# A change to a kernel

A Trainium2 kernel in raw Bass. Each change is traced through the code before it is run; then its result is given, and at the end why.

## The inputs

The reference program's inputs, by name, type and shape:

~~~text
x: float32 [16, 1024, 512]
ctx_768: float32 [16, 64, 384]
L0_xattn_Wq: float32 [512, 512]
L0_xattn_Wk: float32 [384, 512]
L0_xattn_Wv: float32 [384, 512]
L0_xattn_Wo: float32 [512, 512]
L0_xattn_bo: float32 [512]
L0_ffn_gate_w: bfloat16 [32, 512]
L0_ffn_bias: float32 [32]
L0_ffn_W1: bfloat16 [32, 512, 256]
L0_ffn_W3: bfloat16 [32, 512, 256]
L0_ffn_W2: bfloat16 [32, 256, 512]
L0_ffn_sw1: bfloat16 [256, 512]
L0_ffn_sw3: bfloat16 [256, 512]
L0_ffn_sw2: bfloat16 [512, 256]
~~~

## The kernel

This version passes the check below. Parts that the changes do not touch are left out, as marked.

~~~python
# ... lines 1 to 3 stand in the diff
F32 = mybir.dt.float32
F32R = mybir.dt.float32r
F16 = mybir.dt.float16
BF16 = mybir.dt.bfloat16
I32 = mybir.dt.int32
U32 = mybir.dt.uint32
ALU = mybir.AluOpType
ACT = mybir.ActivationFunctionType
AX = mybir.AxisListType
P = 128
B, S, D = 16, 1024, 512
SKV, DC = 64, 384
H, DH = 8, 64
KD, KC = D // P, DC // P
PAIRS = H // 2
E, TOP, CAP, I = 32, 4, 512, 256
TOKENS = B * S
TILES = TOKENS // P
GROUPS = TILES // 4
TPB = S // P
SLOTS = E * CAP
KI = I // P
ROW = D + E
PAD = CAP
EPS = 1e-5
# ... lines 29 to 42 stand in the diff
    return t if 0 <= t < TILES else None
# ... lines 44 to 49 left out
def roots_at(n):
    k = (n - ROOTS) // 2
    return k if (n - ROOTS) % 2 == 0 and 0 <= k < TILES // 2 + LATER else None
# ... lines 53 to 55 left out
def kv_job(n):
    for bp in range(PAIRB):
        for q in range(2):
# ... lines 59 to 64 stand in the diff
    if count > 0:
        eng.wait_ge(sem, count)
def build(nc, x, xT, ctxT, wqT, wk, wv, wo, bo, gateT, bias, w1, w3, w2, sw1T, sw3T, sw2T, out):
# ... lines 68 to 70 left out
def tokens_and_experts(nc, x, xT, ctxT, wqT, wk, wv, wo, bo, gateT, bias, w1, w3, w2, sw1T, sw3T, sw2T, out, x2aug, table):
    stack = ExitStack()
    with stack:
        ident = stack.enter_context(nc.sbuf_tensor("ident", [P, P], F32))
        memory = ExitStack()
        def sb(name, shape, dt):
            return memory.enter_context(nc.sbuf_tensor(name, shape, dt))
        def pb(name):
            return memory.enter_context(nc.psum_tensor(name, [P, 512], F32))
        def sem(name):
            return stack.enter_context(nc.semaphore(name))
        wqc = sb("wqc", [P, PAIRS, D], F32)
        wo_sb = sb("wo_sb", [P, PAIRS, D], F32)
        kbd = sb("kbd", [P, 2, PAIRS, P], F32)
        vbd = sb("vbd", [P, 2, PAIRS, P], F32)
        wk_sb = sb("wk_sb", [P, KC, H * DH], F32)
# ... lines 87 to 100 stand in the diff
        bo_parts = sb("bo_parts", [SKV, D], F32R)
        ctx_sb = sb("ctx_sb", [P, KC, 2, SKV], F32)
        xr = sb("xr", [P, 4 * XRING, D], F32)
        up_sb = sb("up_sb", [P, KD, 2 * I], BF16)
        down_sb = sb("down_sb", [P, KI, D], F32R)
        head0 = sb("head0", [SKV, P], F32R)
        gate_sb = sb("gate_sb", [P, KD, E], BF16)
# ... lines 108 to 114 stand in the diff
        rsum = sb("rsum", [P, H], F32)
        st1 = sb("st1", [P, 4, 6], F32)
        mv = sb("mv", [P, 2, 2, 2, 2], F32)
        nt = sb("nt", [P, 2, 4], F32)
# ... lines 119 to 124 stand in the diff
        best = sb("best", [P, 4, 8], F32)
        taken = sb("taken", [P, 4, E + TOP], F32)
        member = sb("member", [P, 4, E], BF16)
        before = sb("before", [P, E], BF16)
# ... lines 129 to 132 left out
        over = sb("over", [P, 4, E], F32)
# ... lines 134 to 138 left out
        tok = sb("tok", [P, TILES], I32)
        slot = sb("slot", [P, 2, 4, TOP], I32)
# ... lines 141 to 147 stand in the diff
        kv_ps = PREP_ps[:, :].rearrange("p (q b j) -> p q b j", q=PAIRS, b=2)
        wk_loaded, wv_loaded, wo_loaded, wq_loaded = sem("wk_loaded"), sem("wv_loaded"), sem("wo_loaded"), sem("wq_loaded")
        bo_loaded, ffn_loaded, down_loaded, fill_stored = sem("bo_loaded"), sem("ffn_loaded"), sem("down_loaded"), sem("fill_stored")
        zero_set, fill_set, const_set, ident_set = sem("zero_set"), sem("fill_set"), sem("const_set"), sem("ident_set")
# ... lines 152 to 154 left out
        fill = xr[:, 10, 0:SLOTS // P].bitcast(I32)
        down_raw = xr[:, 11, :].bitcast(BF16).rearrange("p (c d) -> p c d", c=KI)
        bo_raw = xr[0:33, 12, :]
        mean_q = xr[:, 13, 0:PAIRS]
        x_loaded = [[sem(f"x_loaded{g}_{k}") for k in range(2)] for g in range(XRING)]
        xt_loaded = sem("xt_loaded")
        ctx_loaded = sem("ctx_loaded")
        out_stored = [[sem(f"out_stored{g}_{k}") for k in range(2)] for g in range(XRING)]
        x2_stored = [sem(f"x2_stored{g}") for g in range(2)]
# ... lines 164 to 177 stand in the diff
        g_done, u_done = sem("g_done"), sem("u_done")
        g_free, u_free = sem("g_free"), sem("u_free")
        th_done, ht_hi, ht_lo = sem("th_done"), sem("ht_hi"), sem("ht_lo")
        lexp_done, lexp_plus, score_done, biased_done = sem("lexp_done"), sem("lexp_plus"), sem("score_done"), sem("biased_done")
# ... lines 182 to 184 left out
        over_done, placed, spread, slots_ready = sem("over_done"), sem("placed"), sem("spread"), sem("slots_ready")
# ... lines 186 to 191 left out
        def prep_bank(b, j):
            if b:
                return PREP_ps
            return (PREP_ps, U_ps, G_ps, O_ps, U_ps, G_ps, O_ps, U_ps)[j]
# ... lines 196 to 198 left out
        def x_tile(t):
            return xr[:, t % (4 * XRING), :]
# ... lines 201 to 203 left out
        with nc.Block() as block:
            @block.sync
            def _(sp):
# ... lines 207 to 209 left out
                def load_tokens(g, k):
# ... lines 211 to 215 left out
                    if g == 3 and k == 0:
                        sp.wait_ge(bo_ready, 1)
# ... lines 218 to 226 stand in the diff
                    sp.dma_start(wqc[:, :, :], wqT.rearrange("(c p) d -> p c d", p=P)).then_inc(wq_loaded, 16)
                    for r in (0, 32):
                        sp.dma_start(bo_raw[r:r + 1], bo.rearrange("(a d) -> a d", a=1)).then_inc(bo_loaded, 16)
# ... lines 230 to 247 left out
                def step(n):
# ... lines 249 to 261 left out
                    g = group_at(n, W_STORE)
# ... lines 263 to 268 stand in the diff
                        sp.dma_start(x2_tiles[t][:, 0:D], x2[:, t % 2, :]).then_inc(x2_stored[t % 2], 16)
                        g, i = t // 4, t % 4
                        after(sp, u_done, g * 4 - 6)
                        for n_lo, part, turned in ((x2_hi, x2_h, x2t_h), (x2_lo, x2_l, x2t_l)):
                            sp.wait_ge(n_lo, t + 1)
                            sp.dma_start_transpose(turned[:, g % 2, :, i * P:(i + 1) * P], part[:, :]).then_inc(x2_turned, 16)
                    t = at(n, XT_LOAD)
# ... lines 276 to 282 stand in the diff
                for n in range(STEPS):
# ... lines 284 to 288 left out
            def _(pe):
                def scores(t):
                    b = t // TPB
                    if t % TPB == 0:
                        pe.wait_ge(prep_hi, b * 8 + 4)
# ... lines 294 to 305 stand in the diff
                def mix(t):
                    b = t // TPB
# ... lines 308 to 320 stand in the diff
                def logits(t):
# ... lines 322 to 344 left out
                def down_tile(bank, i):
                    m = 0
                    for c in range(KI):
                        for part in (ht_h, ht_l):
                            last = pe.matmul(bank[:, :], part[:, c, i * P:(i + 1) * P], down_sb[:, c, :],
                                             start=(m == 0), stop=(m == 2 * KI - 1))
# ... lines 351 to 356 stand in the diff
                    pe.matmul(rank_ps, earlier[:, :], member[:, :, :], start=True, stop=False)
# ... lines 358 to 364 stand in the diff
                def kv(n, bp, q):
                    w = (wk_sb, wv_sb)[q]
                    pe.wait_ge(ctx_loaded, bp * 32 + 32)
                    if bp == 0:
# ... lines 369 to 376 left out
                def prep_chunk(b, j):
# ... lines 378 to 388 left out
                    else:
                        p = j - KD
                        if b == 0 and p == 0:
                            pe.wait_ge(wo_loaded, 16)
                            pe.wait_ge(bo_ready, 1)
                            pe.wait_ge(head_set, 2)
                        last = pe.matmul(bank[:, :], vbd[:, b % 2, p, :], wo_sb[:, p, :], start=True, stop=(p > 0))
# ... lines 396 to 426 stand in the diff
                            after(pe, g_free, g * 4 + c)
# ... lines 428 to 447 left out
                    t = at(n, MIX)
                    if t is not None:
                        mix(t)
# ... lines 451 to 458 stand in the diff
                pe.wait_ge(u_free, GROUPS * 4)
                experts_tensor(pe)
            @block.scalar
            def _(act):
                def step(n):
                    if n == 2:
                        act.wait_ge(bo_loaded, 32)
                        act.wait_ge(head_set, 1)
                        act.activation(bo_parts[0:1, :], bo_raw[0:1], ACT.Copy).then_inc(bo_hi_set, 1)
                        act.activation(bo_parts[32:33, :], bo_raw[32:33], ACT.Copy).then_inc(bo_hi_set, 1)
# ... lines 469 to 484 stand in the diff
                        act.wait_ge(scaled, q + 1)
                        after(act, x2_lo, t - 1)
                        after(act, x2_stored[t % 2], t // 2 * 16)
                        act.activation(x2[:, t % 2, :], x_tile(t), ACT.Identity,
                                       bias=nb2[:, q % 2, t % 2:t % 2 + 1],
                                       scale=rs[:, (q + LATER) % 2, 1, t % 2:t % 2 + 1]).then_inc(x2_done, 1)
                        act.wait_ge(x2_done, t + 1)
                        after(act, x2_turned, t * 32)
                        act.activation(x2_h[:, :], x2[:, t % 2, :], ACT.Copy).then_inc(x2_hi, 1)
                    t = at(n, XT_SPLIT)
# ... lines 495 to 525 stand in the diff
                            last = act.activation(dst[r, :, :, h * SKV:(h + 1) * SKV],
                                                  kv_ps[r].rearrange("p q b j -> p b q j"), ACT.Copy, scale=scale)
                        last.then_inc(kv_read, 1)
# ... lines 529 to 541 left out
                act.wait_ge(xt_lo, TILES)
                for r in range(2):
                    act.wait_ge(x2_stored[r], TILES // 2 * 16)
                    act.wait_ge(w_stored[r], GROUPS // 2 * 16)
# ... lines 546 to 551 stand in the diff
                def file(t, first, end):
                    if t is None:
                        return
                    g, i = t // 4, t % 4
# ... lines 556 to 562 stand in the diff
                        pool.indirect_dma_start(
                            table, bass.IndirectOffsetOnAxis(ap=slot[:, g % 2, i, q:q + 1], axis=0),
                            tok[:, t:t + 1], None, bounds_check=SLOTS - 1, oob_is_err=False).then_inc(scattered[g % 2], 16)
                def step(n):
                    for c in range(2):
                        g = group_at(n, FFN_UP + c + 1)
                        if g is not None:
# ... lines 570 to 572 left out
                            pool.tensor_tensor(ht_l[:, c, :], hid[:, :], ht_h[:, c, :].bitcast(F32),
                                               ALU.subtract).then_inc(ht_lo, 1)
                    file(at(n, TABLE), 0, 2)
# ... lines 576 to 583 stand in the diff
                    if t is not None:
                        pool.wait_ge(rsum_done, t + 1)
                        pool.tensor_tensor(prob[:, t % 2, :, :], prob[:, t % 2, :, :],
                                           rsum[:, :].unsqueeze(2).to_broadcast([P, H, SKV]), ALU.mult).then_inc(prob_done, 1)
# ... lines 588 to 592 left out
                pool.affine_select(out=ident[:, :], in_=ident[:, :], compare_op=ALU.not_equal, fill=1.0,
                                   base=0, pattern=[[-1, P]], channel_multiplier=1).then_inc(ident_set, 1)
                pool.iota(fill.rearrange("p (e c) -> p e c", e=E), [[0, E], [1, CAP // P]], base=TOKENS,
                          channel_multiplier=CAP // P).then_inc(fill_set, 1)
                pool.memset(earlier[:, :], 0.0).then_inc(const_set, 1)
                pool.wait_ge(const_set, 1)
# ... lines 599 to 608 stand in the diff
                    step(n)
                for r in range(2):
                    pool.wait_ge(scattered[r], GROUPS // 2 * 256)
                pool.wait_ge(o_done, TILES)
# ... lines 613 to 620 left out
            def _(dve):
                def roots(n, k):
                    m = roots_at(n)
                    if m is None:
                        return
                    r, later = m % 2, m - LATER
                    half, whole = nt[:, 1, :], nt[:, 0, :]
                    y = rs[:, r].rearrange("p w i -> p (w i)")
                    if k == 0:
                        if m < TILES // 2:
                            dve.wait_ge(agg1, 2 * m + 2)
                            after(dve, exp_done, 2 * m - 2)
                        if later >= 0:
                            dve.wait_ge(agg2, 2 * later + 2)
                            after(dve, x2_done, 2 * later - 2)
# ... lines 636 to 656 stand in the diff
                        dve.wait_ge(x_loaded[g % XRING][t % 4 // 2], (g // XRING) * 16 + 16)
                    after(dve, agg1, t - 3)
                    dve.bn_stats(st1[:, t % 4, :], x_tile(t)).then_inc(bn1, 1)
# ... lines 660 to 676 left out
                def hidden(g, c):
                    dve.wait_ge(u_done, g * 4 + c + 1)
                    dve.wait_ge(g_free, g * 4 + c + 1)
                    dve.tensor_tensor(hid[:, :], hid[:, :], U_ps[:, :], ALU.mult).then_inc(u_free, 1)
                def residual(g, j, bank, done, free):
# ... lines 682 to 690 stand in the diff
                    dve.reciprocal(score[:, :, :], lexp[:, :, :]).then_inc(score_done, 1)
# ... lines 692 to 728 left out
                def weigh_ops(g, k):
# ... lines 730 to 740 left out
                    else:
                        after(dve, w_stored[g % 2], (g // 2) * 16)
                        dve.tensor_tensor(wfull[:, g % 2], wm[:, :, :], wr[:, :].unsqueeze(2).to_broadcast([P, 4, E]),
# ... lines 744 to 750 stand in the diff
                                      ALU.is_ge).then_inc(over_done, 1)
                def slot_rank(g):
                    dve.wait_ge(over_done, g + 1)
                    dve.scalar_tensor_tensor(place[:, :, :], over[:, :, :], -SKIP, rank_ps, ALU.mult,
# ... lines 755 to 762 stand in the diff
                    dve.sem_inc(passed, 1)
                    for i in range(4):
                        dve.max(slot_f[:, i, :], over[:, i, :]).then_inc(spread, 1)
                def slot_list(g):
                    dve.wait_ge(spread, g * 4 + 4)
                    after(dve, scattered[g % 2], (g // 2) * 256)
                    dve.tensor_scalar(slot[:, g % 2, :, :], slot_f[:, :, 0:TOP], -1.0, TOPSLOT, ALU.mult,
                                      ALU.add).then_inc(slots_ready, 1)
                def step(n):
# ... lines 772 to 796 stand in the diff
                    if slots is not None:
                        slot_spread(slots)
                    if s4 is not None:
# ... lines 800 to 839 stand in the diff
                        dve.wait_ge(sum_done, s8 + 1)
                        after(dve, prob_done, s8)
                        dve.reciprocal(rsum[:, :], sums[:, :]).then_inc(rsum_done, 1)
                    if s10 is not None:
# ... lines 844 to 865 stand in the diff
# ... lines 866 to 889 left out
                for c in range(PAIRS):
                    dve.tensor_scalar(wqc[:, c, :], wqc[:, c, :], mean_q[:, c:c + 1], None,
# ... lines 892 to 897 stand in the diff
                    step(n)
                dve.wait_ge(u_done, GROUPS * 4)
                dve.wait_ge(o_done, TILES)
# ... lines 901 to 910 left out
TURNED = 3
# ... lines 912 to 915 left out
def experts(nc, stack, ident, w1, w3, w2, out, x2aug, table):
    def sb(name, shape, dt):
        return stack.enter_context(nc.sbuf_tensor(name, shape, dt))
    def pb(name):
        return stack.enter_context(nc.psum_tensor(name, [P, 512], F32))
    def sem(name):
        return stack.enter_context(nc.semaphore(f"experts_{name}"))
# ... lines 923 to 932 left out
    the = sb("the", [P, 2, CAP], F32)
# ... lines 934 to 1171 left out
~~~

## The check

Each version is built for the chip and then run in the instruction-level simulator with its race detector on. The run must end, and the outputs must be finite and agree with the reference within bounds. A version can fail by a data race, a semaphore race, a deadlock, NaN or inf, wrong values, a read of memory that it has not written, or a refusal by the build. The simulator fills memory that was never written with NaN and refuses most reads of bytes that still belong to an earlier tile.

## Change 1, to the kernel above

~~~diff
--- before.py
+++ after.py
@@ -1,3 +1,4 @@
+import math
 from contextlib import ExitStack
 import concourse.bass as bass
 from concourse import mybir
@@ -29,14 +30,18 @@
 SKIP = float(1 << 20)
 TOPSLOT = float(1 << 22)
 ABSENT, TAKEN = -3.0e38, 3.0e38
-MAGIC = 1597463007.0
+LN2 = math.log(2.0)
+GUESS_SCALE, GUESS_BIAS = -0.5 * LN2 / 2.0 ** 23, 0.5 * LN2 * (127.0 - 0.0435)
+CENTRE = 1.0 + 1.7e-4
+EXPONENT = 0x7F800000
+P_SCALE, M_TOP = 2.0 ** 12, 2.0 ** 14
 XRING = 5
 PAIRB = B // 2
 X_LOAD, LN1_STATS, ROOTS, XT_LOAD, XT_SPLIT, SCORES, MIX, X1 = 2, 4, 6, 6, 7, 8, 9, 10
 X2, LOGITS, FFN_UP, FFN_DOWN = 13, 14, 17, 19
 ROUTE, MEMBERS, SLOTS_AT, WEIGHTS, OUT, W_STORE, TABLE = 17, 18, 19, 20, 20, 21, 20
 STEPS = TILES - 4 + TABLE + 4
-NEWTON = 12
+NEWTON = 7
 LATER = 3
 def at(n, lag):
     t = n - lag
@@ -59,6 +64,11 @@
             if n == max(16 * bp - 1, 0) + 4 * q:
                 return bp, q
     return None, None
+def bound_job(n):
+    for bp in range(PAIRB):
+        if n == max(16 * bp - 1, 0) + 4 + (bp > 0):
+            return bp
+    return None
 def kv_jobs_until(n):
     return sum(kv_job(m)[0] is not None for m in range(n + 1))
 def after(eng, sem, count):
@@ -87,14 +97,16 @@
         wv_sb = sb("wv_sb", [P, KC, H * DH], F32)
         a_h = sb("a_h", [P, 2, KD, D], F32R)
         a_l = sb("a_l", [P, 2, KD, D], F32R)
-        m_h = sb("m_h", [P, 2, PAIRS, D], F32R)
-        m_l = sb("m_l", [P, 2, PAIRS, D], F32R)
+        m_h = sb("m_h", [P, 2, PAIRS, D], F16)
+        m_l = sb("m_l", [P, 2, PAIRS, D], F16)
         prob = sb("prob", [P, 2, H, SKV], F32)
-        pt_h = sb("pt_h", [P, PAIRS * P], F32R)
-        pt_l = sb("pt_l", [P, PAIRS * P], F32R)
-        xt = sb("xt", [P, KD, P], F32)
+        p_h = sb("p_h", [P, D], F16)
+        p_l = sb("p_l", [P, D], F16)
+        pt_h = sb("pt_h", [P, 2, PAIRS, P], F16)
+        pt_l = sb("pt_l", [P, 2, PAIRS, P], F16)
+        xt = sb("xt", [P, 2, KD, P], F32)
         xt_h = sb("xt_h", [P, 2, KD, P], F32R)
-        xt_l = sb("xt_l", [P, KD, P], F32R)
+        xt_l = sb("xt_l", [P, 2, KD, P], F32R)
         x2 = sb("x2", [P, 2, D], F32)
         x2_h = sb("x2_h", [P, D], F16)
         x2_l = sb("x2_l", [P, D], F16)
@@ -108,7 +120,7 @@
         bias_sb = sb("bias_sb", [P, E], F32)
         earlier = sb("earlier", [P, P], BF16)
         ones = sb("ones", [P, P], BF16)
-        first_slot = sb("first_slot", [1, E], BF16)
+        first_slot = sb("first_slot", [2, E], BF16)
         end_slot = sb("end_slot", [P, E], F32)
         top_s = sb("top_s", [P, H], F32)
         sums = sb("sums", [P, H], F32)
@@ -119,6 +131,15 @@
         rs = sb("rs", [P, 2, 2, 2], F32)
         st2 = sb("st2", [P, 4, 6], F32)
         nb2 = sb("nb2", [P, 2, 2], F32)
+        guess_bias = sb("guess_bias", [P, 1], F32)
+        ones_f = sb("ones_f", [P, P], F32)
+        wo_max = sb("wo_max", [P, 1], F32)
+        bo_max = sb("bo_max", [P, 1], F32)
+        v_max = sb("v_max", [P, 1], F32)
+        bound = sb("bound", [P, 1], F32)
+        power = sb("power", [P, 2], F32)
+        m_scale = sb("m_scale", [P, 2], F32)
+        o_scale = sb("o_scale", [P, 2], F32)
         lexp = sb("lexp", [P, 4, E], F32)
         score = sb("score", [P, 4, E], F32)
         biased = sb("biased", [P, 4, E + TOP], F32)
@@ -141,7 +162,7 @@
         slot_f = sb("slot_f", [P, 4, 8], F32)
         wfull = sb("wfull", [P, 2, 4, E], F32)
         place = taken[:, :, 0:E]
-        S_ps, TP_ps, O_ps, TX_ps = pb("S_ps"), pb("TP_ps"), pb("O_ps"), pb("TX_ps")
+        S_ps, O_ps, BOUND_ps = [pb("S_ps0"), pb("S_ps1")], pb("O_ps"), pb("BOUND_ps")
         PREP_ps, R_ps, G_ps, U_ps = pb("PREP_ps"), pb("R_ps"), pb("G_ps"), pb("U_ps")
         logit_ps = R_ps[:, 0:4 * E].rearrange("p (i e) -> p i e", i=4)
         rank_ps = R_ps[:, 4 * E:8 * E].rearrange("p (i e) -> p i e", i=4)
@@ -164,14 +185,16 @@
         w_stored = [sem(f"w_stored{g}") for g in range(2)]
         scattered = [sem(f"scattered{g}") for g in range(2)]
         xt_hi, xt_lo = sem("xt_hi"), sem("xt_lo")
-        scores_done, probs_t_done, o_done = sem("scores_done"), sem("probs_t_done"), sem("o_done")
+        scores_done, p_turned, o_done = sem("scores_done"), sem("p_turned"), sem("o_done")
         x2_turned, logits_done = sem("x2_turned"), sem("logits_done")
         max_done, below_done, sum_done, rsum_done = sem("max_done"), sem("below_done"), sem("sum_done"), sem("rsum_done")
-        exp_done, pt_hi, x2_done, x2_hi = sem("exp_done"), sem("pt_hi"), sem("x2_done"), sem("x2_hi")
+        exp_done, p_hi, x2_done, x2_hi = sem("exp_done"), sem("p_hi"), sem("x2_done"), sem("x2_hi")
         prob_done = sem("prob_done")
-        pt_lo, x1_done, x2_lo = sem("pt_lo"), sem("x1_done"), sem("x2_lo")
+        p_lo, x1_done, x2_lo = sem("p_lo"), sem("x1_done"), sem("x2_lo")
         bn1, agg1, bn2, agg2 = sem("bn1"), sem("agg1"), sem("bn2"), sem("agg2")
-        mv_set, root = sem("mv_set"), sem("root")
+        mv_set, root, guessed = sem("mv_set"), sem("root"), sem("guessed")
+        maxima, v_max_done, bound_set, bound_done, scale_step = (sem("maxima"), sem("v_max_done"), sem("bound_set"),
+                                                                 sem("bound_done"), sem("scale_step"))
         scaled = sem("scaled")
         kv_done, kv_read = sem("kv_done"), sem("kv_read")
         prep_done, prep_hi, prep_lo = sem("prep_done"), sem("prep_hi"), sem("prep_lo")
@@ -218,9 +241,9 @@
                         sp.wait_ge(wq_ready, PAIRS)
                     sp.dma_start(x_pair(g, k), x_pairs[2 * g + k]).then_inc(x_loaded[r][k], 16)
                 def load_turned(t):
-                    after(sp, xt_hi, t)
-                    after(sp, xt_lo, t)
-                    sp.dma_start(xt[:, :, :], xT[t]).then_inc(xt_loaded, 16)
+                    after(sp, xt_hi, t - 1)
+                    after(sp, xt_lo, t - 1)
+                    sp.dma_start(xt[:, t % 2, :, :], xT[t]).then_inc(xt_loaded, 16)
                 def set_up():
                     load_context(0)
                     sp.dma_start(wk_sb[:, :, :], wk.rearrange("(c p) d -> p c d", p=P)).then_inc(wk_loaded, 16)
@@ -263,6 +286,12 @@
                     if g is not None:
                         sp.wait_ge(w_ready, g + 1)
                         sp.dma_start(w_groups[g][:, :, D:ROW], wfull[:, g % 2]).then_inc(w_stored[g % 2], 16)
+                    t = at(n, MIX)
+                    if t is not None:
+                        after(sp, o_done, t - 1)
+                        for split, part, turned in ((p_hi, p_h, pt_h), (p_lo, p_l, pt_l)):
+                            sp.wait_ge(split, t + 1)
+                            sp.dma_start_transpose(turned[:, t % 2, :, :], part[:, :]).then_inc(p_turned, 16)
                     t = at(n, X2)
                     if t is not None:
                         sp.wait_ge(x2_done, t + 1)
@@ -276,7 +305,7 @@
                     if t:
                         load_turned(t)
                     for e in range(4):
-                        if n == TILES + 1 + 2 * e:
+                        if n == TILES + 8 + 2 * e:
                             sp.wait_ge(prep_done, B * 8)
                             load_weights(sp, e)
                 set_up()
@@ -294,12 +323,12 @@
                         pe.wait_ge(prep_lo, b * 8 + 4)
                     pe.wait_ge(xt_hi, t + 1)
                     pe.wait_ge(xt_lo, t + 1)
-                    after(pe, exp_done, t)
+                    after(pe, exp_done, t - 1)
                     m = 0
-                    high = xt_h[:, t % 2, :, :]
+                    high, low = xt_h[:, t % 2, :, :], xt_l[:, t % 2, :, :]
                     for kc in range(KD):
-                        for left, right in ((high, a_h), (high, a_l), (xt_l, a_h)):
-                            last = pe.matmul(S_ps[:, :], left[:, kc, :], right[:, b % 2, kc, :],
+                        for left, right in ((high, a_h), (high, a_l), (low, a_h)):
+                            last = pe.matmul(S_ps[t % 2][:, :], left[:, kc, :], right[:, b % 2, kc, :],
                                              start=(m == 0), stop=(m == 3 * KD - 1))
                             m += 1
                     last.then_inc(scores_done, 1)
@@ -308,13 +337,12 @@
                     if t % TPB == 0:
                         pe.wait_ge(prep_hi, b * 8 + 8)
                         pe.wait_ge(prep_lo, b * 8 + 8)
-                    pe.wait_ge(pt_hi, t + 1)
-                    pe.wait_ge(pt_lo, t + 1)
+                    pe.wait_ge(p_turned, t * 32 + 32)
                     after(pe, x1_done, t)
                     m = 0
                     for p in range(PAIRS):
                         for left, right in ((pt_h, m_h), (pt_h, m_l), (pt_l, m_h)):
-                            last = pe.matmul(O_ps[:, :], left[:, p * P:(p + 1) * P], right[:, b % 2, p, :],
+                            last = pe.matmul(O_ps[:, :], left[:, t % 2, p, :], right[:, b % 2, p, :],
                                              start=(m == 0), stop=(m == 3 * PAIRS - 1))
                             m += 1
                     last.then_inc(o_done, 1)
@@ -351,6 +379,8 @@
                             m += 1
                     return last
                 def rank(g):
+                    if g == 0:
+                        pe.wait_ge(const_set, 9)
                     pe.wait_ge(member_done, g + 1)
                     after(pe, counted, 2 * g)
                     after(pe, rank_read, g)
@@ -358,7 +388,7 @@
                     for i in range(3):
                         pe.matmul(rank_ps[:, i + 1:4, :], ones[:, :],
                                   member[:, i:i + 1, :].to_broadcast([P, 3 - i, E]), start=False, stop=False)
-                    pe.matmul(rank_ps, ones[0:1, :], first_slot[:, :].unsqueeze(1).to_broadcast([1, 4, E]),
+                    pe.matmul(rank_ps, ones[0:2, :], first_slot[:, :].unsqueeze(1).to_broadcast([2, 4, E]),
                               start=False, stop=False)
                     pe.matmul(rank_ps, ones[:, :], before[:, :].unsqueeze(1).to_broadcast([P, 4, E]),
                               start=False, stop=True).then_inc(rank_done, 1)
@@ -396,31 +426,25 @@
                         if p == 0:
                             last = pe.matmul(bank[:, :], head0[:, :], bo_parts[:, :], start=False, stop=True)
                     last.then_inc(prep_done, 1)
-                def turn_probs(t):
-                    if t == 0:
-                        pe.wait_ge(ident_set, 2)
-                        pe.wait_ge(const_set, 5)
-                    pe.wait_ge(prob_done, t + 1)
-                    after(pe, pt_hi, t)
-                    after(pe, pt_lo, t)
-                    for p in range(PAIRS):
-                        last = pe.transpose(TP_ps[:, p * P:(p + 1) * P],
-                                            prob[:, t % 2, 2 * p:2 * p + 2, :].rearrange("p h j -> p (h j)"),
-                                            ident[:, :])
-                    last.then_inc(probs_t_done, 1)
+                def bound_sum(bp):
+                    if bp == 0:
+                        pe.wait_ge(const_set, 9)
+                    pe.wait_ge(bound_set, bp + 1)
+                    after(pe, scale_step, bp * 5)
+                    pe.matmul(BOUND_ps[:, 0:1], ones_f[:, :], bound[:, :], start=True, stop=True).then_inc(bound_done, 1)
                 def step(n):
                     t = at(n, SCORES)
                     if t is not None:
                         scores(t)
-                    t = at(n, MIX)
-                    if t is not None:
-                        turn_probs(t)
                     t = at(n, LOGITS)
                     if t is not None:
                         logits(t)
                     bp, q = kv_job(n)
                     if bp is not None:
                         kv(n, bp, q)
+                    bp = bound_job(n - 1)
+                    if bp is not None:
+                        bound_sum(bp)
                     for c in range(2):
                         g = group_at(n, FFN_UP + c)
                         if g is not None:
@@ -451,8 +475,8 @@
                 for n in range(STEPS):
                     step(n)
                 pe.wait_ge(exp_done, TILES)
-                pe.wait_ge(pt_lo, TILES)
                 pe.wait_ge(x1_done, TILES)
+                pe.wait_ge(scale_step, PAIRB * 5)
                 pe.wait_ge(prep_lo, B * 8)
                 pe.wait_ge(rank_read, GROUPS)
                 pe.wait_ge(g_free, GROUPS * 4)
@@ -469,16 +493,23 @@
                     if n == SCORES + 1:
                         act.wait_ge(down_loaded, 16)
                         act.activation(down_sb[:, :, :], down_raw, ACT.Copy).then_inc(down_ready, 1)
+                    t = at(n, MIX)
+                    if t is not None:
+                        act.wait_ge(prob_done, t + 1)
+                        after(act, p_turned, t * 32)
+                        act.activation(p_h[:, :], prob[:, t % 2, :, :].rearrange("p h j -> p (h j)"), ACT.Copy,
+                                       scale=P_SCALE).then_inc(p_hi, 1)
                     b, j = chunk_at(n, 2)
                     if b is not None:
                         act.wait_ge(prep_done, b * 8 + j + 1)
                         if j < KD:
                             after(act, scores_done, b * TPB - TPB)
-                            dst = a_h[:, b % 2, j, :]
+                            act.activation(a_h[:, b % 2, j, :], prep_bank(b, j)[:, :], ACT.Copy).then_inc(prep_hi, 1)
                         else:
                             after(act, o_done, b * TPB - TPB)
-                            dst = m_h[:, b % 2, j - KD, :]
-                        act.activation(dst, prep_bank(b, j)[:, :], ACT.Copy).then_inc(prep_hi, 1)
+                            act.wait_ge(scale_step, b // 2 * 5 + 4)
+                            act.activation(m_h[:, b % 2, j - KD, :], prep_bank(b, j)[:, :], ACT.Identity,
+                                           scale=m_scale[:, b // 2 % 2:b // 2 % 2 + 1]).then_inc(prep_hi, 1)
                     t = at(n, X2)
                     if t is not None:
                         q = t // 2
@@ -495,31 +526,37 @@
                     if t is not None:
                         act.wait_ge(xt_loaded, t * 16 + 16)
                         after(act, scores_done, t - 1)
-                        act.activation(xt_h[:, t % 2, :, :], xt[:, :, :], ACT.Copy).then_inc(xt_hi, 1)
-                    t = at(n, MIX)
-                    if t is not None:
-                        act.wait_ge(probs_t_done, t + 1)
-                        after(act, o_done, t)
-                        act.activation(pt_h[:, :], TP_ps[:, :], ACT.Copy).then_inc(pt_hi, 1)
+                        act.activation(xt_h[:, t % 2, :, :], xt[:, t % 2, :, :], ACT.Copy).then_inc(xt_hi, 1)
+                    m = roots_at(n)
+                    if m is not None:
+                        if m == 0:
+                            act.wait_ge(const_set, 9)
+                        act.wait_ge(root, m * NEWTON + 1)
+                        act.activation(rs[:, m % 2].rearrange("p w i -> p (w i)"), nt[:, 0, :].bitcast(I32), ACT.Exp,
+                                       bias=guess_bias[:, :], scale=GUESS_SCALE).then_inc(guessed, 1)
                     t = at(n, SCORES)
                     if t is not None:
                         q = t // 2
                         act.wait_ge(below_done, t + 1)
                         act.wait_ge(root, (q + 1) * NEWTON)
-                        after(act, probs_t_done, t - 1)
-                        act.activation(prob[:, t % 2, :, :], S_ps[:, :].rearrange("p (h j) -> p h j", h=H), ACT.Exp,
+                        after(act, p_lo, t - 1)
+                        act.activation(prob[:, t % 2, :, :], S_ps[t % 2][:, :].rearrange("p (h j) -> p h j", h=H), ACT.Exp,
                                        scale=rs[:, q % 2, 0, t % 2:t % 2 + 1]).then_inc(exp_done, 1)
                     g = group_at(n, ROUTE)
                     if g is not None:
                         act.wait_ge(logits_done, g * 4 + 4)
                         after(act, score_done, g)
                         act.activation(lexp[:, :, :], logit_ps, ACT.Exp, scale=-1.0).then_inc(lexp_done, 1)
+                        act.wait_ge(lexp_done, g + 1)
+                        act.activation(lexp[:, :, :], lexp[:, :, :], ACT.Identity, bias=1.0).then_inc(lexp_plus, 1)
                     bp, q = kv_job(n)
                     if bp is not None:
                         if bp == 0:
                             act.wait_ge(zero_set, 3)
                         act.wait_ge(kv_done, bp * 2 + q + 1)
                         after(act, prep_done, bp * 16 - (4 if q == 0 else 0))
+                        if q == 1:
+                            after(act, v_max_done, bp)
                         dst, scale = ((kbd, DH ** -0.5), (vbd, 1.0))[q]
                         for h in range(2):
                             r = slice(h * DH, (h + 1) * DH)
@@ -546,6 +583,7 @@
                 for r in range(XRING):
                     for k in range(2):
                         act.wait_ge(out_stored[r][k], len(range(r, GROUPS, XRING)) * 16)
+                act.wait_ge(ident_set, 2)
                 experts_scalar(act)
             @block.gpsimd
             def _(pool):
@@ -556,7 +594,7 @@
                     if i == 0 and first == 0:
                         if g == 0:
                             pool.wait_ge(fill_stored, (2 * PAD // P + 1) * 16)
-                            pool.wait_ge(const_set, 7)
+                            pool.wait_ge(const_set, 11)
                         pool.wait_ge(slots_ready, g + 1)
                         pool.sem_inc(passed, 1)
                     for q in range(first, end):
@@ -576,8 +614,8 @@
                     t = at(n, XT_SPLIT)
                     if t is not None:
                         pool.wait_ge(xt_hi, t + 1)
-                        after(pool, scores_done, t)
-                        pool.tensor_tensor(xt_l[:, :, :], xt[:, :, :], xt_h[:, t % 2, :, :].bitcast(F32),
+                        after(pool, scores_done, t - 1)
+                        pool.tensor_tensor(xt_l[:, t % 2, :, :], xt[:, t % 2, :, :], xt_h[:, t % 2, :, :].bitcast(F32),
                                            ALU.subtract).then_inc(xt_lo, 1)
                     file(at(n, TABLE), 2, TOP)
                     t = at(n, SCORES)
@@ -599,10 +637,15 @@
                 pool.affine_select(out=earlier[:, :], in_=earlier[:, :], compare_op=ALU.is_ge, fill=1.0,
                                    base=0, pattern=[[-1, P]], channel_multiplier=1).then_inc(const_set, 1)
                 pool.memset(ones[:, :], 1.0).then_inc(const_set, 1)
-                pool.iota(first_slot[:, :], [[CAP, E]], base=0, channel_multiplier=0,
+                pool.memset(first_slot[:, :], -TOPSLOT).then_inc(const_set, 1)
+                pool.wait_ge(const_set, 4)
+                pool.iota(first_slot[0:1, :], [[CAP, E]], base=0, channel_multiplier=0,
                           allow_small_or_imprecise_dtypes=True).then_inc(const_set, 1)
                 pool.memset(before[:, :], 0.0).then_inc(const_set, 1)
-                pool.iota(end_slot[:, :], [[CAP, E]], base=CAP, channel_multiplier=0,
+                pool.memset(guess_bias[:, :], GUESS_BIAS).then_inc(const_set, 1)
+                pool.memset(ones_f[:, :], 1.0).then_inc(const_set, 1)
+                pool.memset(bo_max[:, :], 0.0).then_inc(const_set, 1)
+                pool.iota(end_slot[:, :], [[CAP, E]], base=int(CAP - TOPSLOT), channel_multiplier=0,
                           allow_small_or_imprecise_dtypes=True).then_inc(const_set, 1)
                 pool.iota(tok[:, :], [[P, TILES]], base=0, channel_multiplier=1).then_inc(const_set, 1)
                 for n in range(STEPS):
@@ -636,21 +679,53 @@
                     if k < NEWTON:
                         after(dve, root, m * NEWTON + k)
                     if k == 0:
+                        after(dve, guessed, m)
                         dve.tensor_scalar(whole, mv[:, r, :, :, 1].rearrange("p w i -> p (w i)"), EPS, None, ALU.add).then_inc(root, 1)
-                    elif k == 1:
-                        dve.tensor_scalar(half.bitcast(I32), whole.bitcast(I32), 1, None, ALU.logical_shift_right).then_inc(root, 1)
-                    elif k == 2:
-                        dve.tensor_scalar(y.bitcast(I32), half.bitcast(I32), -1.0, MAGIC, ALU.mult, ALU.add).then_inc(root, 1)
-                    elif k < NEWTON and k % 3 == 0:
+                    elif k < NEWTON and k % 3 == 1:
+                        dve.wait_ge(guessed, m + 1)
                         dve.tensor_tensor(half, y, y, ALU.mult).then_inc(root, 1)
-                    elif k < NEWTON and k % 3 == 1:
-                        dve.scalar_tensor_tensor(half, half, -0.5, whole, ALU.mult, ALU.mult).then_inc(root, 1)
+                    elif k < NEWTON and k % 3 == 2:
+                        dve.scalar_tensor_tensor(half, half, -0.5 * (CENTRE if k < 4 else 1.0), whole, ALU.mult,
+                                                 ALU.mult).then_inc(root, 1)
                     elif k < NEWTON:
-                        dve.scalar_tensor_tensor(y, half, 1.5, y, ALU.add, ALU.mult).then_inc(root, 1)
+                        dve.scalar_tensor_tensor(y, half, 1.5 * (CENTRE if k < 4 else 1.0), y, ALU.add,
+                                                 ALU.mult).then_inc(root, 1)
                     elif later >= 0:
                         dve.wait_ge(root, (m + 1) * NEWTON)
                         dve.scalar_tensor_tensor(nb2[:, later % 2, :], mv[:, r, 1, :, 0], -1.0, rs[:, r, 1, :], ALU.mult,
                                                  ALU.mult).then_inc(scaled, 1)
+                def v_bound(bp):
+                    dve.wait_ge(kv_read, bp * 2 + 2)
+                    after(dve, bound_set, bp)
+                    dve.tensor_reduce(v_max[:, :], vbd[:, :, :, :].rearrange("p b q j -> p (b q j)"), AX.X, ALU.max,
+                                      apply_absolute_value=True).then_inc(v_max_done, 1)
+                    if bp == 0:
+                        dve.wait_ge(const_set, 9)
+                        dve.wait_ge(wo_loaded, 16)
+                        dve.tensor_reduce(wo_max[:, :], wo_sb[:, :, :].rearrange("p q d -> p (q d)"), AX.X, ALU.max,
+                                          apply_absolute_value=True).then_inc(maxima, 1)
+                    dve.wait_ge(v_max_done, bp + 1)
+                    dve.wait_ge(maxima, 2)
+                    after(dve, bound_done, bp)
+                    dve.scalar_tensor_tensor(bound[:, :], v_max[:, :], wo_max[:, :], bo_max[:, :], ALU.mult,
+                                             ALU.add).then_inc(bound_set, 1)
+                def scales(bp):
+                    r, k = slice(bp % 2, bp % 2 + 1), bp * 5
+                    tiles = bp * 2 * TPB
+                    dve.wait_ge(bound_done, bp + 1)
+                    after(dve, prep_hi, (bp - 1) * 16)
+                    after(dve, prep_lo, (bp - 1) * 16)
+                    after(dve, x1_done, tiles - 2 * TPB)
+                    dve.tensor_scalar(power[:, 0:1], BOUND_ps[:, 0:1], 2.0 ** -90, None, ALU.max).then_inc(scale_step, 1)
+                    dve.wait_ge(scale_step, k + 1)
+                    dve.tensor_scalar(power[:, 0:1].bitcast(I32), power[:, 0:1].bitcast(I32), EXPONENT, None,
+                                      ALU.bitwise_and).then_inc(scale_step, 1)
+                    dve.wait_ge(scale_step, k + 2)
+                    dve.reciprocal(power[:, 1:2], power[:, 0:1]).then_inc(scale_step, 1)
+                    dve.wait_ge(scale_step, k + 3)
+                    dve.tensor_scalar(m_scale[:, r], power[:, 1:2], M_TOP, None, ALU.mult).then_inc(scale_step, 1)
+                    dve.tensor_scalar(o_scale[:, r], power[:, 0:1], 1.0 / (M_TOP * P_SCALE), None,
+                                      ALU.mult).then_inc(scale_step, 1)
                 def stats1(t):
                     g = t // 4
                     if t % 2 == 0:
@@ -682,9 +757,6 @@
                     o = x_tile(g * 4 + 2 * j + (1 if bank is U_ps else 0))
                     dve.wait_ge(done, g * 4 + 3 + j)
                     dve.scalar_tensor_tensor(o, bank[:, :], 0.5, o, ALU.mult, ALU.add).then_inc(free, 1)
-                def route_scores(g):
-                    dve.wait_ge(lexp_done, g + 1)
-                    dve.tensor_scalar(lexp[:, :, :], lexp[:, :, :], 1.0, None, ALU.add).then_inc(lexp_plus, 1)
                 def route_sigmoid(g):
                     dve.wait_ge(lexp_plus, g + 1)
                     after(dve, weigh, g * 4)
@@ -744,7 +816,7 @@
                                           ALU.mult).then_inc(w_ready, 1)
                 def slot_over(g):
                     if g == 0:
-                        dve.wait_ge(const_set, 7)
+                        dve.wait_ge(const_set, 11)
                     dve.wait_ge(rank_done, g + 1)
                     after(dve, spread, g * 4)
                     dve.tensor_tensor(over[:, :, :], rank_ps, end_slot[:, :].unsqueeze(1).to_broadcast([P, 4, E]),
@@ -755,8 +827,7 @@
                                              ALU.subtract).then_inc(rank_read, 1)
                 def slot_place(g):
                     dve.wait_ge(rank_read, g + 1)
-                    dve.scalar_tensor_tensor(over[:, :, :], place[:, :, :], TOPSLOT, member[:, :, :], ALU.add,
-                                             ALU.mult).then_inc(placed, 1)
+                    dve.tensor_tensor(over[:, :, :], place[:, :, :], member[:, :, :], ALU.mult).then_inc(placed, 1)
                 def slot_spread(g):
                     dve.wait_ge(placed, g + 1)
                     after(dve, slots_ready, g)
@@ -772,25 +843,36 @@
                     s4, s8, s9, s10, s13 = at(n, LN1_STATS), at(n, SCORES), at(n, MIX), at(n, X1), at(n, X2)
                     early, members = group_at(n, ROUTE), group_at(n, MEMBERS)
                     slots, weights = group_at(n, SLOTS_AT), group_at(n, WEIGHTS)
-                    heads = S_ps[:, :].rearrange("p (h j) -> p h j", h=H)
+                    heads = S_ps[n % 2][:, :].rearrange("p (h j) -> p h j", h=H)
                     up = [group_at(n, FFN_UP + c) for c in range(2)]
                     down = [group_at(n, FFN_DOWN + j) for j in range(2)]
                     if s10 is not None:
                         dve.wait_ge(o_done, s10 + 1)
-                        dve.tensor_tensor(x_tile(s10), x_tile(s10), O_ps[:, :], ALU.add).then_inc(x1_done, 1)
+                        c = s10 // (2 * TPB)
+                        dve.wait_ge(scale_step, c * 5 + 5)
+                        dve.scalar_tensor_tensor(x_tile(s10), O_ps[:, :], o_scale[:, c % 2:c % 2 + 1], x_tile(s10),
+                                                 ALU.mult, ALU.add).then_inc(x1_done, 1)
                     roots(n, 0)
                     if members is not None:
                         route_mark(members)
                         route_count(members)
                     if slots is not None:
                         slot_place(slots)
+                    if s9 is not None:
+                        dve.wait_ge(p_hi, s9 + 1)
+                        after(dve, p_turned, s9 * 32)
+                        dve.scalar_tensor_tensor(p_l[:, :], prob[:, s9 % 2, :, :].rearrange("p h j -> p (h j)"), P_SCALE,
+                                                 p_h[:, :], ALU.mult, ALU.subtract).then_inc(p_lo, 1)
                     b, j = chunk_at(n, 2)
                     if b is not None:
                         dve.wait_ge(prep_hi, b * 8 + j + 1)
-                        hi, lo = (a_h, a_l) if j < KD else (m_h, m_l)
-                        dve.tensor_tensor(lo[:, b % 2, j % KD, :], prep_bank(b, j)[:, :], hi[:, b % 2, j % KD, :].bitcast(F32),
-                                          ALU.subtract).then_inc(prep_lo, 1)
-                    roots(n, 1)
+                        if j < KD:
+                            dve.tensor_tensor(a_l[:, b % 2, j, :], prep_bank(b, j)[:, :], a_h[:, b % 2, j, :].bitcast(F32),
+                                              ALU.subtract).then_inc(prep_lo, 1)
+                        else:
+                            dve.scalar_tensor_tensor(m_l[:, b % 2, j - KD, :], prep_bank(b, j)[:, :],
+                                                     m_scale[:, b // 2 % 2:b // 2 % 2 + 1], m_h[:, b % 2, j - KD, :],
+                                                     ALU.mult, ALU.subtract).then_inc(prep_lo, 1)
                     if members is not None:
                         route_before(members)
                         route_member(members)
@@ -800,40 +882,41 @@
                         stats1(s4)
                     if slots is not None:
                         slot_list(slots)
-                    roots(n, 2)
                     if s13 is not None:
                         dve.wait_ge(x2_hi, s13 + 1)
                         after(dve, x2_turned, s13 * 32)
                         dve.tensor_tensor(x2_l[:, :], x2[:, s13 % 2, :], x2_h[:, :], ALU.subtract).then_inc(x2_lo, 1)
                     if weights is not None:
                         weigh_ops(weights, 0)
-                    roots(n, 3)
                     if s8 is not None:
                         dve.wait_ge(scores_done, s8 + 1)
                         dve.tensor_reduce(top_s[:, :], heads, AX.X, ALU.max).then_inc(max_done, 1)
                     if weights is not None:
                         weigh_ops(weights, 1)
-                    roots(n, 4)
+                    roots(n, 1)
                     if s8 is not None:
                         dve.wait_ge(max_done, s8 + 1)
                         dve.tensor_tensor(heads, heads, top_s[:, :].unsqueeze(2).to_broadcast([P, H, SKV]),
                                           ALU.subtract).then_inc(below_done, 1)
                     if weights is not None:
                         weigh_ops(weights, 2)
-                    roots(n, 5)
-                    if s9 is not None:
-                        dve.wait_ge(pt_hi, s9 + 1)
-                        dve.tensor_tensor(pt_l[:, :], TP_ps[:, :], pt_h[:, :].bitcast(F32), ALU.subtract).then_inc(pt_lo, 1)
-                    roots(n, 6)
+                    roots(n, 2)
+                    roots(n, 3)
                     if s4 is not None:
                         aggregate1(s4)
                     if weights is not None:
                         weigh_ops(weights, 3)
-                    roots(n, 7)
+                    roots(n, 4)
                     if s8 is not None:
                         dve.wait_ge(exp_done, s8 + 1)
                         dve.tensor_reduce(sums[:, :], prob[:, s8 % 2, :, :], AX.X, ALU.add).then_inc(sum_done, 1)
-                    roots(n, 8)
+                    roots(n, 5)
+                    bp = bound_job(n)
+                    if bp is not None:
+                        v_bound(bp)
+                    bp = bound_job(n - 1)
+                    if bp is not None:
+                        scales(bp)
                     if weights is not None:
                         weigh_ops(weights, 4)
                     if s8 is not None:
@@ -844,22 +927,18 @@
                         dve.wait_ge(x1_done, s10 + 1)
                         after(dve, agg2, s10 - 3)
                         dve.bn_stats(st2[:, s10 % 4, :], x_tile(s10)).then_inc(bn2, 1)
-                    roots(n, 9)
-                    if early is not None:
-                        route_scores(early)
+                    roots(n, 6)
                     for c in range(2):
                         if up[c] is not None:
                             gate(up[c], c)
-                    roots(n, 10)
+                    roots(n, NEWTON)
                     for j in range(2):
                         if down[j] is not None:
                             residual(down[j], j, G_ps, g_done, g_free)
-                    roots(n, 11)
                     if early is not None:
                         route_sigmoid(early)
                     if s10 is not None:
                         aggregate2(s10)
-                    roots(n, 12)
                     if early is not None:
                         route_bias(early)
                     for c in range(2):
@@ -892,6 +971,11 @@
                                       ALU.subtract).then_inc(wq_ready, 1)
                 for n in range(STEPS):
                     if n == 3:
+                        dve.wait_ge(const_set, 9)
+                        dve.wait_ge(bo_loaded, 32)
+                        dve.tensor_reduce(bo_max[0:1, :], bo_raw[0:1, :], AX.X, ALU.max,
+                                          apply_absolute_value=True).then_inc(maxima, 1)
+                        dve.wait_ge(maxima, 1)
                         dve.wait_ge(bo_hi_set, 2)
                         dve.tensor_tensor(bo_parts[32:33, :], bo_raw[32:33], bo_parts[32:33, :].bitcast(F32),
                                           ALU.subtract).then_inc(bo_ready, 1)
~~~

### Trace

1. Hunks in order.
   - Constants: new `LN2`, `GUESS_*`, `CENTRE`, `EXPONENT`, `P_SCALE`, `M_TOP`; `NEWTON` goes from 12 to 7; `bound_job` is new.
   - SBUF: `m_h`, `m_l` become F16; `p_h`, `p_l` are new; `pt_h`, `pt_l` become F16 with two slots; `xt` and `xt_l` get two slots; `first_slot` gets two rows; small bound and scale tiles are added.
   - PSUM: `S_ps` becomes two banks, `TP_ps` and `TX_ps` go, `BOUND_ps` comes.
   - Semaphores: `p_turned`, `p_hi`, `p_lo`, `guessed`, `maxima`, `v_max_done`, `bound_set`, `bound_done`, `scale_step`.
   - SP: `load_turned` waits for one tile less; `MIX` transposes by DMA; the expert weight load moves from `TILES + 1` to `TILES + 8`.
   - PE: scores go to alternate banks, mix reads turned F16 operands, `rank` takes a two-row `first_slot`, `bound_sum` replaces `turn_probs`.
   - ACT: `p_h` split, scaled `m_h`, Exp guess for the root, `lexp` plus one, `ident_set` wait at the end.
   - Pool: more constants; `xt_l` in two slots.
   - DVE: shorter roots, `v_bound`, `scales`, scaled x1, `p_l`, no `route_scores`, simpler `slot_place`, `bo_max`.

2. PSUM space: two `S_ps`, `O_ps`, `BOUND_ps`, `PREP_ps`, `R_ps`, `G_ps`, `U_ps` make eight banks of 2 KiB. SBUF: `m_h` and `m_l` fall from 16 KiB to 8 KiB per partition each, which outweighs what `xt`, `xt_l`, `p_h` and `p_l` add (2+2+1+1 KiB, plus small tiles). Space is no trouble.

3. Are the `const_set` counts right? In Pool order: `earlier` memset 1, select 2, `ones` 3, `first_slot` memset 4, iota 5, `before` 6, `guess_bias` 7, `ones_f` 8, `bo_max` 9, `end_slot` 10, `tok` 11. Users of the first nine wait for 9, and `slot_over` and `file` wait for 11. The iota over row 0 follows `pool.wait_ge(const_set, 4)`. The counts fit.

4. Slot arithmetic. Rank now carries 512e − 2^22, each exact in BF16, and the sum is an integer below 2^24. `end_slot` has base 512 − 2^22, so `is_ge` is shifted on both sides. `place` = −over·2^20 − rank already contains +2^22, so multiplying by `member` gives what the old `(place + TOPSLOT) * member` gave. Values are preserved.

5. Double banks for scores. Tile t uses `S_ps[t % 2]`; DVE uses `S_ps[n % 2]` with t = n − 8, the same parity. `after(pe, exp_done, t - 1)` means the Exp of tile t−2 has read that bank. `prob[t % 2]` is rewritten after `p_lo` ≥ t−1, so p_l of t−2, which itself waited for p_h, is finished.

6. Do two transposes on one semaphore `p_turned` mix between tiles? PE waits for t·32+32. SP issues tile t's after `p_hi` ≥ t+1, and ACT's p_h of tile t follows `after(act, p_turned, t * 32)`. So all 32 increments of tile t−1 have arrived before tile t's transposes start. No mixing. The slot `pt_h[:, t % 2]` is free by `after(sp, o_done, t - 1)`.

7. Roots: k=0 adds EPS, then ACT waits `root` ≥ 7m+1 and writes the guess; DVE k=1 waits `guessed` ≥ m+1; k = 1..6 bring `root` to 7(m+1), the count ACT's Exp and the final step wait for. k=0 also waits for `exp_done` and `x2_done`, so the `rs` slot's old readers are finished. Closed.

8. Bound chain: bp=0 has `v_bound` at n=4, `bound_sum` and `scales` at n=5. `scales` makes five increments; `m_scale` is the fourth, and ACT waits for `b // 2 * 5 + 4`; x1 waits for c·5+5. `bo_max` (n=3) is the first of two `maxima`, `wo_max` the second. `bo_raw` is read before `bo_ready`, which guards the load over it. This holds on the printed lines.

9. Now `load_turned`: `after(sp, xt_hi, t - 1)`, `after(sp, xt_lo, t - 1)`, then `sp.dma_start(xt[:, t % 2, :, :], xT[t]).then_inc(xt_loaded, 16)`. Bytes: the slot of tile t was last used by t−2, and `xt_hi`, `xt_lo` ≥ t−1 say its split is done. The data slot is safe.

10. What of the semaphore? There is still one `xt_loaded`, and ACT waits `act.wait_ge(xt_loaded, t * 16 + 16)`. Before the change, load t waited for `xt_hi` ≥ t, so load t−1 had landed and been read. After it, load t only knows that load t−2 landed. Loads t−1 and t can therefore be in flight together.

11. First trip: load 0 is issued in `set_up`. Load 1 comes at n=7, where `after(sp, xt_hi, 0)` is no wait. ACT splits tile 0 at n=7 with `xt_loaded` ≥ 16. Nothing printed makes SP wait for load 0 before it issues load 1.

12. Middle trip, n=50: load 44 is issued; load 43 was issued at n=49. Could another SP wait order them? SP at n=50 waits for `p_hi` and `p_lo` of tile 41, `x2_done`, `x2_hi` and `x2_lo` of tile 37. ACT issues p_h and x2 of step 50 before its `XT_SPLIT` of tile 43, and DVE's p_l and x2_l need only those. The waits DVE makes on `p_turned` and `x2_turned` concern transposes issued before load 43 in step 49. So nothing orders load 43's completion before load 44's issue; only `xt_hi` ≥ 43, which is tile 42, does. The wait for 43·16+16 = 704 can be met by part of load 43 plus part of load 44.

13. Does a single queue rescue it? The Trainium skill's DMA page says completion is not FIFO per issuing engine, and that two DMAs in flight sharing one semaphore let the earlier wait pass before its data has landed: one semaphore per in-flight slot. The kernel itself follows this elsewhere: `x2_stored[t % 2]`, `w_stored[g % 2]` and `x_loaded[g][k]` are split. `xt` gained a second slot without a second semaphore.

14. Remaining places. `ident` lost its PE wait and gained an ACT wait before `experts_scalar`; its readers are in left-out lines, so this stays undecided. The weight load at `TILES + 8` is later, with buffers in left-out lines. The F16 matmul operands are paired F16 with F16, and DVE and ACT write them to SBUF, which is legal.

15. Weighing: the `xt_loaded` wait can be satisfied by increments of two unordered loads, from the first tiles on and whatever the timing, since the missing order is structural. The same hole also leaves ACT's read of `xt` unordered with its own load, but the ambiguous wait is the direct form. A semaphore race is the forecast.

Verdict before the run: it fails with a semaphore race (chance of passing: 12 in 100).

### Result

The version failed with a semaphore race.

~~~text
SemaphoreRace: SP (I-84) increments semaphore 128:xt_loaded from 32 to 48 and is not ordered after Activation (I-13535)'s wait for it >= 32, which can be met by SP (I-81) (incremented it to 32) and also by this update: on hardware the wait may pass after either.
~~~

## Trying a fix

Steps 10 and 13 found it: Activation's wait for `xt_loaded` >= 32 is tile 1's, I-81 and I-84 likely loads 1 and 2, the latter raising 32 to 48. Each `xt` slot needs its own semaphore, which keeps both slots usable.

~~~diff
--- before.py
+++ after.py
@@ -179,5 +179,5 @@
         mean_q = xr[:, 13, 0:PAIRS]
         x_loaded = [[sem(f"x_loaded{g}_{k}") for k in range(2)] for g in range(XRING)]
-        xt_loaded = sem("xt_loaded")
+        xt_loaded = [sem(f"xt_loaded{g}") for g in range(2)]
         ctx_loaded = sem("ctx_loaded")
         out_stored = [[sem(f"out_stored{g}_{k}") for k in range(2)] for g in range(XRING)]
@@ -244,5 +244,5 @@
                     after(sp, xt_hi, t - 1)
                     after(sp, xt_lo, t - 1)
-                    sp.dma_start(xt[:, t % 2, :, :], xT[t]).then_inc(xt_loaded, 16)
+                    sp.dma_start(xt[:, t % 2, :, :], xT[t]).then_inc(xt_loaded[t % 2], 16)
                 def set_up():
                     load_context(0)
@@ -525,5 +525,5 @@
                     t = at(n, XT_SPLIT)
                     if t is not None:
-                        act.wait_ge(xt_loaded, t * 16 + 16)
+                        act.wait_ge(xt_loaded[t % 2], t // 2 * 16 + 16)
                         after(act, scores_done, t - 1)
                         act.activation(xt_h[:, t % 2, :, :], xt[:, t % 2, :, :], ACT.Copy).then_inc(xt_hi, 1)
~~~

On one parity, load t waits for `xt_hi` >= t - 1, so the split of tile t - 2 has already waited for its own load; no increment can stand in for another. The count t // 2 * 16 + 16 matches. One more semaphore is taken. Tile 0's load is likely `load_turned(0)` in a left-out line, and a later fault could still be hidden, but the other printed chains close. Chance of passing: 83 in 100.

The patched version passed the check.

The pass bears out the cause and the split by parity, which cures the fault at the cost of one more semaphore; loads into the two `xt` slots may still overlap. The forecast's `load_turned(0)` is a guess at a left-out line, marked as likely. The pass proves no other hunk alone, and the patched version was not run on a chip. A wait in `load_turned` for `xt_hi` to reach t, as before the change, would also give the missing order, but it would take back the overlap of the loads.

## Why change 1 failed

The rule, from the message, is that a wait must not be open to being met also by an update that it did not count and that is ordered neither after the wait nor after the increments it counted. `load_turned` used to wait for `xt_hi` and `xt_lo` to reach t, so load t was issued only after ACT had passed its wait for tile t−1 and read it.

A chip is exposed too: ACT could split partly stale or unwritten `xt` bytes (not run there); the Trainium skill's DMA page reports such stale reads on trn2.

The trace in hindsight. Steps 10, 12 and 13 decided it, with the cause that the message names. One detail in step 14 is false: of the F16 matmul operands that the change brings, ACT and DVE write only `m_h` and `m_l`, while `pt_h` and `pt_l` are written by SP's `dma_start_transpose` from `p_h` and `p_l`. The verdict does not rest on it. Step 10 also grants load t too much, and step 9's safe slot falls with it: under one counter ACT's wait for tile t−2 may itself pass early, so `xt_hi` ≥ t−1 does not prove that load t−2 landed.

Steps 11 and 12 rest partly on left-out lines of SP's `step`, so their claims of no other order are limited to printed lines. The message names the update to 32, likely load 1's, only as one that meets tile 1's wait.

The second fault in step 15, ACT reading `xt` without its load having landed, goes with the same repair. The patched version settles for this check the doubts left in step 14 (`ident`, the moved weight load), as those lines are unchanged.

To carry over. When a DMA target gains a second slot and its issue wait is relaxed by one trip, check whether the completion semaphore was split as well; two loads in flight on one counter can leave the earlier wait ambiguous.
